# Start-up reordered: first input statistics, variance work and half-tile normalisation moved ahead of the Vector rounds, with fewer Exp table preloads

A Trainium2 kernel in raw Bass, reviewed for correctness before it was run.

## The reference

~~~python
import numpy as np
import jax
import jax.numpy as jnp
def _softmax(x, axis=-1):
    return jax.nn.softmax(x, axis=axis)
def _gelu(x):
    return jax.nn.gelu(x, approximate=True)
def _silu(x):
    return jax.nn.silu(x)
def _sigmoid(x):
    return jax.nn.sigmoid(x)
def _layernorm(x, axis=-1, eps=1e-05):
    m = jnp.mean(x, axis=axis, keepdims=True)
    v = jnp.var(x, axis=axis, keepdims=True)
    return (x - m) / jnp.sqrt(v + eps)
def _scatter_add(tgt, idx, src, axis=0):
    return tgt.at[idx].add(src)
def _segment_sum(src, seg, n):
    return jax.ops.segment_sum(src, seg, n)
kernel_name = 'mk_seq_preln_d1_jaxref_r8_0ba1be'
def setup_inputs(seed: int=0):
    np.random.seed(seed)
    _w = jnp.asarray
    def _L0_attn_setup():
        import jax, jax.numpy as jnp
        import numpy as np
        LN_EPS = 1e-05
        WKV_EPS = 1e-08
        def _layernorm(x, g, b):
            mu = jnp.mean(x, axis=-1, keepdims=True)
            var = jnp.mean((x - mu) ** 2, axis=-1, keepdims=True)
            return (x - mu) * jax.lax.rsqrt(var + LN_EPS) * g + b
        def _time_mix(xn, Wr, Ww, Wk, Wv, Wo, time_decay):
            r = jax.nn.sigmoid(jnp.einsum('bsd,ed->bse', xn, Wr))
            w = -jnp.exp(jnp.einsum('bsd,ed->bse', xn, Ww))
            k = jnp.einsum('bsd,ed->bse', xn, Wk)
            v = jnp.einsum('bsd,ed->bse', xn, Wv)
            ewk = jnp.exp(w + k)
            decay = jnp.exp(time_decay)
            def step(carry, inp):
                num, den = carry
                e, vt = inp
                num = decay * num + e * vt
                den = decay * den + e
                wkv = num / (den + WKV_EPS)
                return ((num, den), wkv)
            B, S, D = xn.shape
            init = (jnp.zeros((B, D), xn.dtype), jnp.zeros((B, D), xn.dtype))
            (num_f, den_f), wkv = jax.lax.scan(step, init, (jnp.swapaxes(ewk, 0, 1), jnp.swapaxes(v, 0, 1)))
            wkv = jnp.swapaxes(wkv, 0, 1)
            out = jnp.einsum('bsd,ed->bse', r * wkv, Wo)
            final_state = jnp.stack([num_f, den_f], axis=1)
            return (out, final_state)
        def _channel_mix(xn, Wkey, Wval, Wrec):
            k = jnp.einsum('bsd,fd->bsf', xn, Wkey)
            k = jnp.square(jax.nn.relu(k))
            v = jnp.einsum('bsf,df->bsd', k, Wval)
            r = jax.nn.sigmoid(jnp.einsum('bsd,ed->bse', xn, Wrec))
            return r * v
        def _reference_tuple_inner(x, ln1_g, ln1_b, ln2_g, ln2_b, Wr, Ww, Wk, Wv, Wo, time_decay, time_first, Wkey, Wval, Wrec):
            tm, new_state = _time_mix(_layernorm(x, ln1_g, ln1_b), Wr, Ww, Wk, Wv, Wo, time_decay)
            x = x + tm
            x = x + _channel_mix(_layernorm(x, ln2_g, ln2_b), Wkey, Wval, Wrec)
            return (x, new_state)
        key = jax.random.key(seed)
        ks = jax.random.split(key, 16)
        B, S, D, F = (4, 256, 128, 512)
        xavier_d = float(np.sqrt(6.0 / (D + D)))
        xavier_df = float(np.sqrt(6.0 / (D + F)))
        u = lambda k, sh, s: jax.random.uniform(k, sh, jnp.float32, -s, s)
        return {'x': jax.random.normal(ks[0], (B, S, D), jnp.float32), 'ln1_g': jnp.ones((D,), jnp.float32), 'ln1_b': jnp.zeros((D,), jnp.float32), 'ln2_g': jnp.ones((D,), jnp.float32), 'ln2_b': jnp.zeros((D,), jnp.float32), 'Wr': u(ks[1], (D, D), xavier_d), 'Ww': u(ks[2], (D, D), xavier_d), 'Wk': u(ks[3], (D, D), xavier_d), 'Wv': u(ks[4], (D, D), xavier_d), 'Wo': u(ks[5], (D, D), xavier_d), 'time_decay': jax.random.uniform(ks[6], (D,), jnp.float32, -1.0, 0.0), 'time_first': jax.random.uniform(ks[7], (D,), jnp.float32, -1.0, 1.0), 'Wkey': u(ks[8], (F, D), xavier_df), 'Wval': u(ks[9], (D, F), xavier_df), 'Wrec': u(ks[10], (D, D), xavier_d)}
    _L0_attn_in = _L0_attn_setup()
    def _L0_ffn_setup():
        import jax, jax.numpy as jnp
        import numpy as np
        B, S, H = (2, 256, 128)
        N, F, SF, K = (16, 128, 512, 1)
        key = jax.random.key(seed)
        ks = jax.random.split(key, 7)
        std = 0.02
        return {'hidden_states': jax.random.normal(ks[0], (B, S, H), dtype=jnp.float32), 'router_w': jax.random.normal(ks[1], (N, H), dtype=jnp.float32) * std, 'gate_up_proj': jax.random.normal(ks[2], (N, H, 2 * F), dtype=jnp.float32) * std, 'down_proj': jax.random.normal(ks[3], (N, F, H), dtype=jnp.float32) * std, 'shared_gate_w': jax.random.normal(ks[4], (SF, H), dtype=jnp.float32) * std, 'shared_up_w': jax.random.normal(ks[5], (SF, H), dtype=jnp.float32) * std, 'shared_down_w': jax.random.normal(ks[6], (H, SF), dtype=jnp.float32) * std}
    _L0_ffn_in = _L0_ffn_setup()
    _d = {'L0_attn_x': _L0_attn_in['x'], 'L0_attn_ln1_g': _L0_attn_in['ln1_g'], 'L0_attn_ln1_b': _L0_attn_in['ln1_b'], 'L0_attn_ln2_g': _L0_attn_in['ln2_g'], 'L0_attn_ln2_b': _L0_attn_in['ln2_b'], 'L0_attn_Wr': _L0_attn_in['Wr'], 'L0_attn_Ww': _L0_attn_in['Ww'], 'L0_attn_Wk': _L0_attn_in['Wk'], 'L0_attn_Wv': _L0_attn_in['Wv'], 'L0_attn_Wo': _L0_attn_in['Wo'], 'L0_attn_time_decay': _L0_attn_in['time_decay'], 'L0_attn_time_first': _L0_attn_in['time_first'], 'L0_attn_Wkey': _L0_attn_in['Wkey'], 'L0_attn_Wval': _L0_attn_in['Wval'], 'L0_attn_Wrec': _L0_attn_in['Wrec'], 'L0_ffn_router_w': _L0_ffn_in['router_w'], 'L0_ffn_gate_up_proj': _L0_ffn_in['gate_up_proj'], 'L0_ffn_down_proj': _L0_ffn_in['down_proj'], 'L0_ffn_shared_gate_w': _L0_ffn_in['shared_gate_w'], 'L0_ffn_shared_up_w': _L0_ffn_in['shared_up_w'], 'L0_ffn_shared_down_w': _L0_ffn_in['shared_down_w']}
    _x0 = _d['L0_attn_x']
    _d['L0_attn_x'] = jax.random.normal(jax.random.fold_in(jax.random.key(seed), 1), (16, 512, 128), dtype=_x0.dtype)
    del _x0
    return _d
def reference(L0_attn_x, L0_attn_ln1_g, L0_attn_ln1_b, L0_attn_ln2_g, L0_attn_ln2_b, L0_attn_Wr, L0_attn_Ww, L0_attn_Wk, L0_attn_Wv, L0_attn_Wo, L0_attn_time_decay, L0_attn_time_first, L0_attn_Wkey, L0_attn_Wval, L0_attn_Wrec, L0_ffn_router_w, L0_ffn_gate_up_proj, L0_ffn_down_proj, L0_ffn_shared_gate_w, L0_ffn_shared_up_w, L0_ffn_shared_down_w):
    def _L0_attn_ref(x, ln1_g, ln1_b, ln2_g, ln2_b, Wr, Ww, Wk, Wv, Wo, time_decay, time_first, Wkey, Wval, Wrec):
        import jax, jax.numpy as jnp
        import numpy as np
        LN_EPS = 1e-05
        WKV_EPS = 1e-08
        def _layernorm(x, g, b):
            mu = jnp.mean(x, axis=-1, keepdims=True)
            var = jnp.mean((x - mu) ** 2, axis=-1, keepdims=True)
            return (x - mu) * jax.lax.rsqrt(var + LN_EPS) * g + b
        def _time_mix(xn, Wr, Ww, Wk, Wv, Wo, time_decay):
            r = jax.nn.sigmoid(jnp.einsum('bsd,ed->bse', xn, Wr))
            w = -jnp.exp(jnp.einsum('bsd,ed->bse', xn, Ww))
            k = jnp.einsum('bsd,ed->bse', xn, Wk)
            v = jnp.einsum('bsd,ed->bse', xn, Wv)
            ewk = jnp.exp(w + k)
            decay = jnp.exp(time_decay)
            def step(carry, inp):
                num, den = carry
                e, vt = inp
                num = decay * num + e * vt
                den = decay * den + e
                wkv = num / (den + WKV_EPS)
                return ((num, den), wkv)
            B, S, D = xn.shape
            init = (jnp.zeros((B, D), xn.dtype), jnp.zeros((B, D), xn.dtype))
            (num_f, den_f), wkv = jax.lax.scan(step, init, (jnp.swapaxes(ewk, 0, 1), jnp.swapaxes(v, 0, 1)))
            wkv = jnp.swapaxes(wkv, 0, 1)
            out = jnp.einsum('bsd,ed->bse', r * wkv, Wo)
            final_state = jnp.stack([num_f, den_f], axis=1)
            return (out, final_state)
        def _channel_mix(xn, Wkey, Wval, Wrec):
            k = jnp.einsum('bsd,fd->bsf', xn, Wkey)
            k = jnp.square(jax.nn.relu(k))
            v = jnp.einsum('bsf,df->bsd', k, Wval)
            r = jax.nn.sigmoid(jnp.einsum('bsd,ed->bse', xn, Wrec))
            return r * v
        def _reference_tuple_inner(x, ln1_g, ln1_b, ln2_g, ln2_b, Wr, Ww, Wk, Wv, Wo, time_decay, time_first, Wkey, Wval, Wrec):
            tm, new_state = _time_mix(_layernorm(x, ln1_g, ln1_b), Wr, Ww, Wk, Wv, Wo, time_decay)
            x = x + tm
            x = x + _channel_mix(_layernorm(x, ln2_g, ln2_b), Wkey, Wval, Wrec)
            return (x, new_state)
        return _reference_tuple_inner(x, ln1_g, ln1_b, ln2_g, ln2_b, Wr, Ww, Wk, Wv, Wo, time_decay, time_first, Wkey, Wval, Wrec)[0]
    def _L0_ffn_ref(hidden_states, router_w, gate_up_proj, down_proj, shared_gate_w, shared_up_w, shared_down_w):
        import jax, jax.numpy as jnp
        import numpy as np
        B, S, H = (2, 256, 128)
        N, F, SF, K = (16, 128, 512, 1)
        b, s, h = hidden_states.shape
        hidden = hidden_states.reshape(-1, h)
        t = hidden.shape[0]
        logits = hidden @ router_w.T
        top_vals, top_idx = jax.lax.top_k(logits, K)
        scores = jnp.full_like(logits, -jnp.inf)
        scores = scores.at[jnp.arange(t)[:, None], top_idx].set(top_vals)
        scores = jax.nn.sigmoid(scores.astype(jnp.float32)).astype(hidden.dtype)
        routed_in = hidden[None, :, :] * scores.T[:, :, None]
        gate_up = jnp.einsum('nth,nhf->ntf', routed_in, gate_up_proj)
        gate, up = jnp.split(gate_up, 2, axis=-1)
        routed_out = jnp.einsum('ntf,nfh->nth', up * jax.nn.silu(gate), down_proj)
        expert_sum = routed_out.sum(axis=0)
        shared = jax.nn.silu(hidden @ shared_gate_w.T) * (hidden @ shared_up_w.T) @ shared_down_w.T
        return (shared + expert_sum).reshape(b, s, h)
    x = L0_attn_x
    x = x + _L0_attn_ref(_layernorm(x, axis=-1), L0_attn_ln1_g, L0_attn_ln1_b, L0_attn_ln2_g, L0_attn_ln2_b, L0_attn_Wr, L0_attn_Ww, L0_attn_Wk, L0_attn_Wv, L0_attn_Wo, L0_attn_time_decay, L0_attn_time_first, L0_attn_Wkey, L0_attn_Wval, L0_attn_Wrec)
    x = x + _L0_ffn_ref(_layernorm(x, axis=-1), L0_ffn_router_w, L0_ffn_gate_up_proj, L0_ffn_down_proj, L0_ffn_shared_gate_w, L0_ffn_shared_up_w, L0_ffn_shared_down_w)
    return x
_drawn_inputs = setup_inputs
def setup_inputs(seed=0):
    import zlib
    import numpy as np
    out = dict(_drawn_inputs(seed))
    spreads = {'L0_attn_ln1_g': (1.0, 0.2),
     'L0_attn_ln1_b': (0.0, 0.287),
     'L0_attn_ln2_g': (1.0, 0.2),
     'L0_attn_ln2_b': (0.0, 0.343)}
    factors = {'L0_ffn_router_w': 8.0,
     'L0_ffn_gate_up_proj': 8.0,
     'L0_ffn_down_proj': 8.0,
     'L0_ffn_shared_gate_w': 8.0,
     'L0_ffn_shared_up_w': 8.0,
     'L0_ffn_shared_down_w': 8.0}
    for name, (base, spread) in spreads.items():
        noise = np.random.default_rng([zlib.crc32(name.encode()), seed]).standard_normal(out[name].shape)
        drawn = base * np.exp(spread * noise) if base else spread * noise
        out[name] = jnp.asarray(drawn.astype(out[name].dtype))
    for name, factor in factors.items():
        out[name] = (out[name] * factor).astype(out[name].dtype)
    return out
~~~

## The kernel before

This version passed the check below.

Parts that the change does not touch are left out, as marked.

~~~python
from contextlib import ExitStack
import numpy as np
import concourse.bass as bass
from concourse import mybir
FP32 = mybir.dt.float32
BF16 = mybir.dt.bfloat16
I32 = mybir.dt.int32
U32 = mybir.dt.uint32
ALU = mybir.AluOpType
ACT = mybir.ActivationFunctionType
AX = mybir.AxisListType.X
PE_ENGINE, SP_ENGINE, ACT_ENGINE = mybir.EngineType.PE, mybir.EngineType.SP, mybir.EngineType.Activation
P = 128
B, S, D = 16, 512, 128
F = 512
NE, EF, SF = 16, 128, 512
NTOK = B * S
T = S
G = T // P
NT = NTOK // T
HALF = T // 2
LN_EPS, WKV_EPS = 1e-5, 1e-8
ROW = 2 * D + 1
EW = 2 * EF + D
REGION = NTOK + P
FILL_ROW = NE * REGION
NS = NTOK // P + NE
NP = NS // 2
RING = 12
PACK = 5
WORDS = NS // PACK
NO_TOKEN = 1 << 20
XR, HR = 4, NT
A_TILES, B_TILES, C_TILES = (0, 1, 2, 3, 4, 5, 6, 7, 8, 9, 10, 11, 12, 13, 14), (8,), (13, 14, 15)
LATE = [(0, 1), (1, 1), (2, 1), (3, 1), (4, 1), (5, 1), (6, 1), (7, 1), (9, 1), (10, 1), (11, 1), (12, 1), (13, 1), (14, 1), (15, 0), (15, 1)]
N_LATE = len(LATE)
MAIN = {}
# ... lines 38 to 42 left out
MAIN_COLS = _at
VEC = {n: i for i, n in enumerate(("g1", "b1", "g2", "b2", "decay"))}
PER = dict(
    agA=2, pA=3, xn1tok=1, xn0=1, T1=1, xn1T=1, Wp=1, Kp=1, Rp=1, Vp=1, ew=1, z=1, e=1, er1=2, ev=1,
    den=1, num=1, q=1, rq0=1, p0=1, p1=1, rq2=1, p2=1, TM2=1, p3=1, a=1,
    agC=2, pC=2, an=1, xa=1, T2=1, xn2T=1, K0=1, kr0=1, k20=1, VAL0=1, K1=1, kr1=1, k21=1, VAL1=1, K2=1,
# ... lines 49 to 56 left out
WHO = {}
for _n in ("G0", "U0", "sg0", "ac0", "G1", "U1", "sg1", "ac1", "D1", "base"):
    WHO[_n] = A_TILES
for _n in ("hG0", "hU0", "hsg0", "hac0", "hD0", "hG1", "hU1", "hsg1", "hac1", "hD1", "hbase"):
    WHO[_n] = B_TILES
for _n in ("cG0", "cU0", "csg0", "cac0", "cD0", "cG1", "cU1", "csg1", "cac1", "cD1", "cbase"):
    WHO[_n] = C_TILES
SLOT_SEMS = ("xT6", "xhT", "xw", "xGU", "xsg", "xact", "xDN", "xy")
# ... lines 65 to 67 left out
for _n in ("lG", "lU", "lsg", "lac", "lD", "lsh"):
    WHO[_n] = range(len(C_TILES), N_LATE)
def program(nc, x, w_main, w_exp, vecs, out):
    sorted_rows = nc.dram_tensor("sorted_rows", [FILL_ROW + P, ROW], FP32)
    sorted_ap = sorted_rows.ap()
    x_tiles = x.rearrange("(t g p) d -> t p g d", p=P, g=G)
    with ExitStack() as ctx:
        def sb(name, cols, dt=FP32):
            return ctx.enter_context(nc.sbuf_tensor(name, [P] + (list(cols) if isinstance(cols, tuple) else [cols]), dt))
        def ring(name, n, cols=T, dt=FP32):
            return [sb(f"{name}{i}", cols, dt) for i in range(n)]
        s = {n: ctx.enter_context(nc.semaphore(n)) for n in PER}
        for n in ("w_in0", "w_in1", "w_in2", "w_in3", "v_in", "fill_out", "xout11", "const_p", "const_d", "decay_s", "tab", "tab_mm",
                  *(f"x_in{i}" for i in range(XR)), *(f"scat{i}" for i in range(3)),
                  *(f"{n}{i}" for n in ("xr_in", "xout") for i in range(8)), "tl_out", "tl_add", "tl_in"):
            s[n] = ctx.enter_context(nc.semaphore(n))
        def wait(eng, name, t, k=None):
            of = WHO.get(name, range(NT))
            count = sum(1 for u in of if u <= t)
            if count:
                eng.wait_ge(s[name], (count - 1) * PER[name] + (PER[name] if k is None or t not in of else k))
        wm = sb("wm", MAIN_COLS)
        wexp = sb("wexp", NE * EW)
        vec = sb("vec", len(VEC))
        ident = sb("ident", P)
# ... lines 93 to 95 left out
        decay = sb("decay", T)
        half8 = sb("half8", (2, G))
        rev = sb("rev", (G, NE))
        region = sb("region", NE)
# ... lines 100 to 110 left out
        shared = sb("shared", 8 * 2 * ROW)
        xin = [shared[:, i * T:(i + 1) * T] for i in range(XR)]
        xn0 = [shared[:, (XR + i) * T:(XR + i + 1) * T] for i in range(4)]
        xn1tok, xn1T, ew, e, er = (ring(n, 2) for n in ("xn1tok", "xn1T", "ew", "e", "er"))
        ev, den, num, q = (ring(n, 2) for n in ("ev", "den", "num", "q"))
        a, an, xn2T, th, rv, h = (ring(n, 2) for n in ("a", "an", "xn2T", "th", "rv", "h"))
# ... lines 117 to 119 left out
        sgC, actC = ev, den
        late_to = xn1tok + xn1T + ew + kr[0:2]
        rows = ring("rows", 3, (G, ROW))
        xr = [shared[:, i * 2 * ROW:(i + 1) * 2 * ROW].rearrange("p (j c) -> p j c", j=2) for i in range(8)]
        xr = (xr + [rows[i // 2][:, i % 2 * 2:i % 2 * 2 + 2, :] for i in range(4)])[:RING]
        stA, stC, stE = (ring(n, 2, (G, 6)) for n in ("stA", "stC", "stE"))
        mvA, mvC, mvE = (ring(n, 3, (G, 2)) for n in ("mvA", "mvC", "mvE"))
        smA = ring("smA", 3, (6, G))
        smC, smE = ring("smC", 3, (2, G)), ring("smE", 3, (4, G))
        mx, ths, sc, cm, posf = (ring(n, 2, G) for n in ("mx", "ths", "sc", "cm", "posf"))
# ... lines 130 to 145 left out
        XW = len(xw)
        bank = [ctx.enter_context(nc.psum_tensor(f"bank{i}", [P, T], FP32)) for i in range(8)]
        ACC, SMALL = bank[0], bank[1]
        KE_BANK = [bank[2], bank[3], bank[4], bank[5]]
        REC_B, W_B, K_B, R_B, V_B = bank[2], bank[2], bank[3], bank[4], bank[5]
        T4_B, T1_B, TM_B, T2_B = bank[6], bank[6], bank[7], bank[7]
        XT6_B, XGU_B, XDN_B = bank[6], [bank[4], bank[7]], [bank[5], bank[1]]
        LG = SMALL[:, 0:G * NE].rearrange("p (g e) -> p g e", e=NE)
        RK5 = SMALL[:, G * NE:(2 * G + 1) * NE].rearrange("p (g e) -> p g e", e=NE)
        RK, TOT = RK5[:, 0:G, :], RK5[:, G, :]
        TAB = SMALL
# ... lines 157 to 161 left out
        def flat(tile):
            return tile[:, :, :].rearrange("p g e -> p (g e)")
        def sh_of(u):
            return late_to[u // 2][:, u % 2 * HALF:(u % 2 + 1) * HALF]
        def base_of(t):
            return rows[t % 3][:, :, D + 1:ROW]
        ROUNDS = 23
        def at_round(n):
            return lambda behind, of=range(NT): [n - behind] if n - behind in of else []
        TAB_ROWS = 15
        ACT_STORES = 4
        SP_LOADS, GP_LOADS = [u for u in range(0, N_LATE, 2) if u % 6 != 4], [u for u in range(0, N_LATE, 2) if u % 6 == 4]
        HALF_TILE = 10
        WARM_FIRST, WARM_BEFORE, WARM_BEHIND = 20, (8, 12), 4
        FULL_SLOTS = NTOK // P - NE
        FILL_PAIRS = range(4, 4 + NE)
        FIRST_LATE = len(C_TILES)
        STEPS_BEFORE, LATE_TURN, LATE_AFTER = 4, 4, 12
        GU_BEHIND, DN_BEHIND = 1, 3
        W_BEHIND = GU_BEHIND - 1
        TURNS = NP + DN_BEHIND
        def pair(m, behind):
            return [m - behind] if 0 <= m - behind < NP else []
        def two_pairs(m):
            return [m] if m < NP and m % 2 == 0 else []
        def late_order():
            order = [(FIRST_LATE, 0), (FIRST_LATE, 1)]
# ... lines 189 to 191 left out
        def late_bank(u, step):
            n = 2 * (u - FIRST_LATE) + step
            return (bank[6], bank[7]) if n == 0 else (bank[4], bank[5]) if n == 1 else (bank[2], bank[3])
        def late_steps(m):
            steps = late_order()[STEPS_BEFORE:]
            if m < 2:
                return steps[m:m + 1]
            if m >= NP:
                last, at_ = steps[len(steps) - LATE_AFTER:], m - NP
                return last[at_:at_ + 1] if m < TURNS - 1 else last[at_:]
            between = steps[2:len(steps) - LATE_AFTER]
            return [step for i, step in enumerate(between) if LATE_TURN + i * (NP - LATE_TURN) // len(between) == m]
# ... lines 204 to 207 left out
        LOADED = 16
# ... lines 209 to 214 left out
        def loaded(k):
            i, lap = k % RING, k // RING + 1
            return (f"xr_in{i}", 32 * lap) if i < 8 else (f"x_in{i - 8}", 16 * (NT // XR) + 32 * lap)
        def stored(k):
            i, lap, none = k % RING, k // RING + 1, 16 if k == NP - 1 else 0
            if i < 8:
                return f"xout{i}", 32 * lap - none
            if i == 11:
                return "xout11", 32 * lap - none
            return f"scat{i - 8}", 16 * G * len(range(i - 8, NT, 3)) + 32 * lap - none
        def stores(k):
            return range(2) if k < NP - 1 else range(1)
        def late_act(u):
            return actB if u % 2 else actC
        def late_sg(u):
            return sgB if u % 2 else sgC
# ... lines 231 to 259 left out
        def _(sp):
            cut = MAIN["Wkey"][0]
            cut2 = MAIN["router"][0]
            def load_x(t):
                wait(sp, "xa", t - XR)
                sp.dma_start(by_group(xin[t % XR]), x_tiles[t]).then_inc(s[f"x_in{t % XR}"], 16)
            load_x(0)
            sp.dma_start(vec[:, :], vecs).then_inc(s["v_in"], 16)
            load_x(1)
            sp.dma_start(wm[:, 0:cut], w_main[:, 0:cut]).then_inc(s["w_in0"], 16)
            load_x(2)
            sp.dma_start(wm[:, cut:cut2], w_main[:, cut:cut2]).then_inc(s["w_in1"], 16)
            load_x(3)
            sp.dma_start(wm[:, cut2:], w_main[:, cut2:]).then_inc(s["w_in2"], 16)
            sp.wait_ge(s["const_d"], 4)
            sp.dma_start(sorted_ap[FILL_ROW:FILL_ROW + P, :], filler[:, :]).then_inc(s["fill_out"], 16)
            for t in range(XR, NT):
                load_x(t)
                if t == XR:
                    for n in range(2):
                        part = slice(n * NE // 2 * EW, (n + 1) * NE // 2 * EW)
                        sp.dma_start(wexp[:, part], w_exp[:, part]).then_inc(s["w_in3"], 16)
            sp.wait_ge(s["tab"], TAB_ROWS + 2)
            first_rows = list(entries(SP_ENGINE, row_i, 0, FILL_ROW, LOADED))
            sp.wait_ge(s["fill_out"], 16)
            for t in range(NT - 3, NT):
                wait_scattered(sp, t)
            for k in range(NP):
# ... lines 288 to 290 left out
                if k in FILL_PAIRS:
                    sp.dma_start(sorted_ap[bass.ds(tails[k - FILL_PAIRS[0]], P), :], filler[:, :]).then_inc(s["fill_out"], 16)
                if k == FULL_SLOTS // 2:
                    sp.wait_ge(s["fill_out"], 16 * (NE + 1))
                if at_ == 0 and k:
                    first_rows[:] = entries(SP_ENGINE, row_i, 2 * k, FILL_ROW, LOADED)
# ... lines 297 to 305 left out
        def _(pe):
# ... lines 307 to 334 left out
            def warm(count):
                for _ in range(count):
                    mm(ACC[:, 0:P], ident[:, :], ident[:, :], start=True, stop=True)
            pe.wait_ge(s["const_p"], 2)
            warm(WARM_FIRST)
            pe.wait_ge(s["const_p"], 6)
            def table_rows():
                pe.wait_ge(s["tab"], TAB_ROWS)
                mm(TAB[0:1, 0:P], rowm[:, :], ident[:, :], start=True, stop=True)
                mm(TAB[0:1, P:P + WORDS], eidc[:, :], place[:, :], start=True, stop=True).then_inc(s["tab_mm"], 1)
            def late_step(u, step):
                tile, half = LATE[u]
# ... lines 347 to 367 left out
            def one_round(n):
                at = at_round(n)
                for t in at(1):
                    if t == 1:
                        warm(WARM_BEFORE[0])
                    wait(pe, "xn1tok", t)
                    wait(pe, "hT", t - 4)
                    wait(pe, "xn1T", t - 1)
                    if t == 0:
                        pe.wait_ge(s["const_d"], HALF_TILE)
                    transposes(T1_B, xn1tok[t % 2], "T1")
                    if t < 2:
# ... lines 380 to 403 left out
                for t in at(3):
                    wait(pe, "xn2T", t)
                    if t == 0:
                        pe.wait_ge(s["w_in1"], 16)
                    wait(pe, "hsg0", t - 2)
                    wait(pe, "sg0", t - 2)
# ... lines 410 to 435 left out
                for t in at(1):
                    wait(pe, "xn1T", t)
                    if t == 0:
                        pe.wait_ge(s["w_in0"], 16)
                    wait(pe, "th", t - 2)
                    wait(pe, "ew", t - 1)
# ... lines 442 to 507 left out
                for t in at(4, A_TILES):
                    wait(pe, "hT", t)
                    if t == 0:
                        pe.wait_ge(s["w_in2"], 16)
                    wait(pe, "csg0", t - 1)
                    wait(pe, "th", t + 1)
# ... lines 514 to 598 left out
        def _(act_e):
            af = nc.scalar.activation
            act_e.wait_ge(s["v_in"], 16)
            af(decay1[:, :], V("decay"), ACT.Exp).then_inc(s["decay_s"], 1)
            act_e.wait_ge(s["const_p"], 6)
            words = []
            def load_words():
                late_step(FIRST_LATE, 0)
                act_e.wait_ge(s["tab"], TAB_ROWS + 3)
                words.extend(entries(ACT_ENGINE, eid_i, 0, NE ** PACK - 1, WORDS))
            def late_step(u, step):
# ... lines 610 to 619 left out
            def one_round(n):
# ... lines 621 to 627 left out
                    wait(act_e, "sc", t - 2)
                    af(ths[t % 2][:, :], mx[t % 2][:, :], ACT.Tanh, scale=0.5).then_inc(s["ths"], 1)
                for t in at(7, C_TILES):
                    if t == C_TILES[-1]:
                        load_words()
                    wait(act_e, "cD1", t)
                    wait(act_e, "Vp", t + 3)
                    wait(act_e, "e", t + 3)
                    af(sh_of(t - C_TILES[0]), ACC[:, 0:HALF], ACT.Copy).then_inc(s["cbase"], 1)
                for t in at(2):
                    wait(act_e, "pA", t)
                    wait(act_e, "T1", t - 2)
                    for g in range(G if t else 2):
                        ins = af(grp(xn1tok[t % 2], g), grp(xin[t % XR], g), ACT.Identity, bias=smA[t % 3][:, 5, g:g + 1],
                                 scale=smA[t % 3][:, 4, g:g + 1])
                    ins.then_inc(s["xn1tok"], 1)
                for t in at(4):
                    wait(act_e, "T2", t)
                    af(xn2T[t % 2][:, :], T2_B[:, :], ACT.Identity, bias=V("b2"), scale=V("g2")).then_inc(s["xn2T"], 1)
                for t in at(6, A_TILES):
                    wait(act_e, "G1", t)
                    wait(act_e, "ac1", t - 1)
                    af(sgA[1][:, :], bank[4][:, :], ACT.Silu).then_inc(s["sg1"], 1)
                for t in at(6, B_TILES):
                    wait(act_e, "hG0", t)
# ... lines 653 to 670 left out
                    af(kr[1][:, :], KE_BANK[1][:, :], ACT.Relu).then_inc(s["kr1"], 1)
                    wait(act_e, "REC", t)
                    wait(act_e, "rv", t - 2)
                    af(th[t % 2][:, :], REC_B[:, :], ACT.Tanh, scale=0.5).then_inc(s["th"], 1)
                for t in at(5):
                    wait(act_e, "pE", t)
                    wait(act_e, "T4", t - 2)
                    for g in range(G):
                        ins = af(grp(h[t % 2], g), base_of(t)[:, g, :], ACT.Identity, bias=smE[t % 3][:, 3, g:g + 1],
                                 scale=smE[t % 3][:, 1, g:g + 1])
                    ins.then_inc(s["h"], 1)
                for t in at(2):
                    if t:
                        nc.scalar.preload_act_table(ACT.Exp)
                    wait(act_e, "Wp", t)
                    wait(act_e, "e", t - 2)
                    af(ew[t % 2][:, :], W_B[:, :], ACT.Exp).then_inc(s["ew"], 1)
                for t in at(4):
                    wait(act_e, "K3", t)
                    wait(act_e, "k23", t - 1)
                    af(kr[3][:, :], KE_BANK[3][:, :], ACT.Relu).then_inc(s["kr3"], 1)
                    wait(act_e, "kr0", t)
                    wait(act_e, "VAL0", t - 1)
                    af(k2[0][:, :], kr[0][:, :], ACT.Square).then_inc(s["k20"], 1)
                for t in at(6, C_TILES):
                    wait(act_e, "cG0", t)
                    wait(act_e, "num", t + 3)
                    af(sgC[0][:, :], bank[2][:, :], ACT.Silu).then_inc(s["csg0"], 1)
                for t in at(5):
                    wait(act_e, "T4", t)
                    af(hT[t % HR][:, :], T4_B[:, :], ACT.Copy).then_inc(s["hT"], 1)
                for t in at(2):
                    if t:
                        nc.scalar.preload_act_table(ACT.Exp)
                    wait(act_e, "z", t)
                    af(e[t % 2][:, :], ew[t % 2][:, :], ACT.Exp).then_inc(s["e"], 1)
                for t in at(4):
                    wait(act_e, "kr2", t)
                    wait(act_e, "VAL2", t - 1)
                    af(k2[2][:, :], kr[2][:, :], ACT.Square).then_inc(s["k22"], 1)
                for t in at(2):
                    wait(act_e, "Rp", t)
                    wait(act_e, "q", t - 2)
                    af(er[t % 2][:, :], R_B[:, :], ACT.Exp, scale=-1.0).then_inc(s["er1"], 1)
                for t in at(4):
                    wait(act_e, "kr1", t)
# ... lines 717 to 721 left out
                for t in at(6, C_TILES):
                    wait(act_e, "cG1", t)
                    wait(act_e, "num", t + 3)
                    af(sgC[1][:, :], bank[4][:, :], ACT.Silu).then_inc(s["csg1"], 1)
                for t in at(5, A_TILES):
                    wait(act_e, "G0", t)
                    wait(act_e, "ac0", t - 1)
                    af(sgA[0][:, :], bank[2][:, :], ACT.Silu).then_inc(s["sg0"], 1)
            for n in range(ROUNDS):
                one_round(n)
            act_e.wait_ge(s["w_in3"], 32)
            wait(act_e, "T1", NT)
            wait(act_e, "Vp", NT)
# ... lines 735 to 753 left out
        def _(dve):
            v = nc.vector
            nconst = [0]
            def const(ins):
                nconst[0] += 1
                ins.then_inc(s["const_d"], 1)
                dve.wait_ge(s["const_d"], nconst[0])
            const(v.memset(half8[:, :, :], -0.5))
            const(v.memset(decay[:, :], 0.0))
            const(v.memset(filler[:, :], 0.0))
            const(v.memset(filler[:, D:D + 1].bitcast(I32), NO_TOKEN))
            def bn_stats_of(st, src, done):
                for g in range(G):
                    ins = v.bn_stats(st[:, g, :], src(g))
                ins.then_inc(s[done], 1)
            def bn_aggr_of(mv, st, done):
                for g in range(G):
                    ins = v.bn_aggr(mv[:, g, :], st[:, g, :])
                ins.then_inc(s[done], 1)
            def normed(dst, src, mv, rs, done):
                for g in range(G):
                    ins = v.tensor_scalar(grp(dst, g), src(g), mv[:, g, 0:1], rs[:, g:g + 1], ALU.subtract, ALU.mult)
                ins.then_inc(s[done], 1)
            def consts():
                for j in range(PACK):
                    ins = v.memset(place16[:, :, j], float(NE ** j))
                const(ins)
                dve.wait_ge(s["const_p"], 6)
                const(v.tensor_scalar(region0[:, :], col_no[:, :], float(REGION), None, ALU.mult))
                const(v.tensor_copy(region[:, :], region0[:, :]))
                const(v.tensor_scalar(part_row0[:, :], col_no[:, :], float(REGION // P - 1), float(-FILL_ROW // P), ALU.mult, ALU.add))
                const(v.tensor_scalar(part_eid[:, :], col_no[:, :], float(-NE), None, ALU.add))
            def half_tile():
                wait(dve, "pA", 0, 2)
                for g in range(2, G):
                    ins = v.tensor_scalar(grp(xn1tok[0], g), grp(xin[0], g), mvA[0][:, g, 0:1], smA[0][:, 4, g:g + 1],
                                          ALU.subtract, ALU.mult)
                const(ins)
            def more_consts():
                for g in range(G):
                    ins = v.tensor_scalar(rev[:, g, :], col_no[:, :], -1.0, float(NE), ALU.mult, ALU.add)
                const(ins)
                const(v.tensor_tensor(place4[:, :, :], place16[:, :, :], ident[:, 0:NS].rearrange("p (w k) -> p w k", k=PACK), ALU.mult))
                const(v.reduce_sum(place[:, :], place4[:, :, :], AX))
                dve.wait_ge(s["decay_s"], 1)
                const(v.tensor_scalar(decay[:, :], decay[:, :], decay1[:, 0:1], None, ALU.add))
            ntab = [0]
            def tab(ins):
                ntab[0] += 1
                ins.then_inc(s["tab"], 1)
                dve.wait_ge(s["tab"], ntab[0])
            def tables():
                wait(dve, "reg", NT - 1)
                tab(v.tensor_tensor(cnt_i[:, :], region[:, :], region0[:, :], ALU.subtract))
                tab(v.tensor_scalar(nsl_i[:, :], cnt_i[:, :], P.bit_length() - 1, None, ALU.logical_shift_right))
                tab(v.tensor_copy(nsl[:, :], nsl_i[:, :]))
                tab(v.tensor_tensor_scan(cum[:, :], one16[:, :], nsl[:, :], 0.0, ALU.mult, ALU.add))
                tab(v.tensor_tensor(behind[:, :], slot_p[:, :], cum[:, NE - 1:NE], ALU.subtract))
                tab(v.tensor_tensor(part_row[:, :], nsl[:, :], part_row0[:, :], ALU.add))
                tab(v.tensor_scalar(sums[:, 0, :], cum[:, :], slot_p[:, 0:1], None, ALU.is_le))
                tab(v.scalar_tensor_tensor(sums[:, 1, :], cum[:, :], slot_p[:, 0:1], nsl[:, :], ALU.is_le, ALU.mult))
                tab(v.scalar_tensor_tensor(sums[:, 2, :], col_no[:, :], behind[:, 0:1], part_row[:, :], ALU.is_equal, ALU.mult))
                tab(v.scalar_tensor_tensor(sums[:, 3, :], col_no[:, :], behind[:, 0:1], part_eid[:, :], ALU.is_equal, ALU.mult))
                tab(v.reduce_sum(sum4[:, :], sums[:, :, :], AX))
                tab(v.tensor_scalar(local[:, :], sum4[:, 1:2], -1.0, slot_p[:, 0:1], ALU.mult, ALU.add))
                tab(v.scalar_tensor_tensor(rowq[:, :], sum4[:, 0:1], float(REGION // P), local[:, :], ALU.mult, ALU.add))
                tab(v.tensor_scalar(rowm[:, :], rowq[:, :], sum4[:, 2:3], float(FILL_ROW // P), ALU.add, ALU.min))
                tab(v.tensor_scalar(eidc[:, :], sum4[:, 0:1], sum4[:, 3:4], float(NE - 1), ALU.add, ALU.min))
                assert ntab[0] == TAB_ROWS
                tab(v.tensor_copy(tail_i[:, :], region[:, :]))
            def row_tables():
                dve.wait_ge(s["tab_mm"], 1)
                tab(v.tensor_scalar(row_i[0:1, :], TAB[0:1, 0:NS], float(P), None, ALU.mult))
                tab(v.tensor_copy(eid_i[0:1, :], TAB[0:1, P:P + WORDS]))
            def one_round(n):
                at = at_round(n)
                for t in at(6):
                    wait(dve, "posf", t)
                    wait_scattered(dve, t - 3)
                    v.tensor_copy(posi[t % 3][:, :], posf[t % 2][:, :]).then_inc(s["posi"], 1)
                for t in at(2):
                    wait(dve, "Kp", t)
                    wait(dve, "ew", t)
                    v.tensor_tensor(ew[t % 2][:, :], K_B[:, :], ew[t % 2][:, :], ALU.subtract).then_inc(s["z"], 1)
                for t in at(6):
                    wait(dve, "prk", t)
                    v.tensor_tensor(region[:, :], TOT, region[:, :], ALU.add).then_inc(s["reg"], 1)
# ... lines 841 to 853 left out
                for t in at(3):
# ... lines 855 to 858 left out
                    v.tensor_tensor(a[t % 2][:, :], TM_B[:, :], xn0[t % 4][:, :], ALU.add).then_inc(s["a"], 1)
                    wait(dve, "a", t)
                    bn_stats_of(stC[t % 2], lambda g: grp(a[t % 2], g), "agC")
                for t in at(6, B_TILES):
                    wait(dve, "hsg1", t)
                    wait(dve, "hU1", t)
                    v.tensor_tensor(actB[1][:, :], sgB[1][:, :], bank[5][:, :], ALU.mult).then_inc(s["hac1"], 1)
                for t in at(3):
                    wait(dve, "agC", t, 1)
                    wait(dve, "pC", t - 3)
                    bn_aggr_of(mvC[t % 3], stC[t % 2], "agC")
                for t in at(0):
                    dve.wait_ge(s[f"x_in{t % XR}"], 16 * (t // XR + 1))
                    wait(dve, "agA", t - 2)
                    bn_stats_of(stA[t % 2], lambda g: grp(xin[t % XR], g), "agA")
                    wait(dve, "agA", t, 1)
                    wait(dve, "pA", t - 3)
                    wait(dve, "xn1tok", t - 3)
                    bn_aggr_of(mvA[t % 3], stA[t % 2], "agA")
                for t in at(6, B_TILES):
                    wait(dve, "hD1", t)
                    v.tensor_tensor(base_of(t)[:, 2:4, :], by_group(ACC)[:, 2:4, :],
                                    base_of(t)[:, 2:4, :], ALU.add).then_inc(s["hbase"], 1)
                for t in at(2):
                    wait(dve, "e", t)
                    wait(dve, "q", t - 2)
                    v.tensor_tensor_scan(den[t % 2][:, :], decay[:, :], e[t % 2][:, :], 0.0, ALU.mult, ALU.add).then_inc(s["den"], 1)
                for t in at(5):
                    wait(dve, "LG", t)
                    wait(dve, "ths", t - 2)
                    v.reduce_max(mx[t % 2][:, :], LG, AX).then_inc(s["mx"], 1)
                for t in at(3):
                    wait(dve, "pC", t)
                    wait(dve, "T2", t - 2)
                    normed(an[t % 2], lambda g: grp(a[t % 2], g), mvC[t % 3], smC[t % 3][:, 1, :], "an")
                for t in at(2):
                    wait(dve, "e", t)
# ... lines 896 to 910 left out
                for t in at(2):
# ... lines 912 to 914 left out
                    v.scalar_tensor_tensor(q[t % 2][:, :], den[t % 2][:, :], WKV_EPS, er[t % 2][:, :], ALU.add, ALU.mult).then_inc(s["q"], 1)
                for t in at(5, A_TILES):
                    wait(dve, "sg0", t)
                    wait(dve, "U0", t)
                    v.tensor_tensor(actA[0][:, :], sgA[0][:, :], bank[3][:, :], ALU.mult).then_inc(s["ac0"], 1)
                for t in at(4):
# ... lines 921 to 928 left out
                    wait(dve, "x2", t)
                    bn_stats_of(stE[t % 2], lambda g: base_of(t)[:, g, :], "agE")
                    wait(dve, "agE", t, 1)
                    wait(dve, "pE", t - 3)
                    wait(dve, "h", t - 3)
                    bn_aggr_of(mvE[t % 3], stE[t % 2], "agE")
                for t in at(2):
                    wait(dve, "q", t)
                    v.reciprocal(grp(q[t % 2], 1), grp(q[t % 2], 1))
                for t in at(5, B_TILES):
                    wait(dve, "hsg0", t)
                    wait(dve, "hU0", t)
                    v.tensor_tensor(actB[0][:, :], sgB[0][:, :], bank[3][:, :], ALU.mult).then_inc(s["hac0"], 1)
                for t in at(5, A_TILES):
                    wait(dve, "sg1", t)
                    wait(dve, "U1", t)
# ... lines 945 to 955 left out
                for t in at(5):
                    wait(dve, "RK", t)
                    wait(dve, "reg", t - 1)
                    v.tensor_tensor(prk[t % 2][:, :, :], RK, region[:, :].unsqueeze(1).to_broadcast([P, G, NE]), ALU.add).then_inc(s["prk"], 1)
                    wait(dve, "prk", t)
                    v.tensor_tensor(pmk[t % 2][:, :, :], prk[t % 2][:, :, :], oh[t % 2][:, :, :], ALU.mult).then_inc(s["pmk"], 1)
                    wait(dve, "pmk", t)
                    v.reduce_sum(posf[t % 2][:, :], pmk[t % 2][:, :, :], AX).then_inc(s["posf"], 1)
                for t in at(5, A_TILES):
                    wait(dve, "D1", t)
                    v.tensor_tensor(base_of(t)[:, 0:2, :], by_group(ACC)[:, 0:2, :],
                                    base_of(t)[:, 0:2, :], ALU.add).then_inc(s["base"], 1)
            for n in range(ROUNDS):
                one_round(n)
                if n == 1:
                    consts()
                    half_tile()
                    more_consts()
            def late_step(u, step):
                if step < 2:
                    wait(dve, "lsg", u, step + 1)
                    wait(dve, "lU", u, step + 1)
                    wait(dve, "lD", u - 2, step + 1)
                    if u < FIRST_LATE + 2:
                        wait(dve, f"cD{step}", NT)
                        wait(dve, f"hD{step}", NT)
                    v.tensor_tensor(late_act(u)[step][:, :], late_sg(u)[step][:, :], late_bank(u, step)[1][:, :], ALU.mult).then_inc(s["lac"], 1)
            for u, step in late_order()[:STEPS_BEFORE]:
                late_step(u, step)
            def one_turn(m):
# ... lines 986 to 1008 left out
        def _(gp):
            g_ = nc.gpsimd
            np_ = [0]
            def const(ins):
                np_[0] += 1
                ins.then_inc(s["const_p"], 1)
                gp.wait_ge(s["const_p"], np_[0])
            g_.memset(ident[:, :], 0.0)
            g_.memset(ones_b[:, :], 1.0)
# ... lines 1018 to 1026 left out
            const(g_.tensor_copy(col_no[:, :], col_i[:, :]))
            gp.wait_ge(s["const_d"], 1)
            def rstd(sm, mv, name, t):
                g_.tensor_scalar(sm[:, 0, :], mv[:, :, 1], 1.0, LN_EPS, ALU.mult, ALU.add).then_inc(s[name], 1)
                wait(gp, name, t, 1)
                g_.tensor_tensor(sm[:, 1, :], sm[:, 0, :], half8[:, 0, :], ALU.pow).then_inc(s[name], 1)
            def one_round(n):
                at = at_round(n)
                for t in at(2):
                    wait(gp, "agA", t)
                    wait(gp, "xn0", t - 3)
                    wait(gp, "xn1tok", t - 3)
                    sm = smA[t % 3]
                    if t == 0:
                        g_.tensor_scalar(sm[:, 0, :], mvA[t % 3][:, :, 0], -1.0, 0.0, ALU.mult, ALU.add)
                        g_.tensor_scalar(sm[:, 2, :], mvA[t % 3][:, :, 1], 1.0 + LN_EPS, LN_EPS * LN_EPS, ALU.mult, ALU.add).then_inc(s["pA"], 1)
                        wait(gp, "pA", t, 1)
                        g_.tensor_tensor(sm[:, 4, :], sm[:, 2, :], half8[:, 0, :], ALU.pow).then_inc(s["pA"], 1)
                        wait(gp, "pA", t, 2)
                        g_.tensor_tensor(sm[:, 5, :], sm[:, 0, :], sm[:, 4, :], ALU.mult).then_inc(s["pA"], 1)
                        const(g_.tensor_scalar(sm[:, 1, :], mvA[t % 3][:, :, 1], 1.0, LN_EPS, ALU.mult, ALU.add))
                        const(g_.tensor_tensor(sm[:, 3, :], sm[:, 1, :], half8[:, 0, :], ALU.pow))
                    else:
                        g_.tensor_scalar(sm[:, 0, :], mvA[t % 3][:, :, 0], -1.0, 0.0, ALU.mult, ALU.add)
                        g_.tensor_scalar(sm[:, 1, :], mvA[t % 3][:, :, 1], 1.0, LN_EPS, ALU.mult, ALU.add)
                        g_.tensor_scalar(sm[:, 2, :], mvA[t % 3][:, :, 1], 1.0 + LN_EPS, LN_EPS * LN_EPS, ALU.mult, ALU.add).then_inc(s["pA"], 1)
                        wait(gp, "pA", t, 1)
                        g_.tensor_tensor(sm[:, 3:5, :], sm[:, 1:3, :], half8[:, :, :], ALU.pow).then_inc(s["pA"], 1)
                        wait(gp, "pA", t, 2)
                        g_.tensor_tensor(sm[:, 5, :], sm[:, 0, :], sm[:, 4, :], ALU.mult).then_inc(s["pA"], 1)
                for t in at(5):
                    wait_scattered(gp, t - 3)
# ... lines 1059 to 1070 left out
                for t in at(6):
                    wait(gp, "agE", t)
                    wait(gp, "h", t - 3)
                    sm = smE[t % 3]
                    g_.tensor_scalar(sm[:, 2, :], mvE[t % 3][:, :, 0], -1.0, 0.0, ALU.mult, ALU.add)
                    rstd(sm, mvE[t % 3], "pE", t)
                    wait(gp, "pE", t, 2)
                    g_.tensor_tensor(sm[:, 3, :], sm[:, 2, :], sm[:, 1, :], ALU.mult).then_inc(s["pE"], 1)
                for t in at(4):
                    wait(gp, "num", t)
# ... lines 1081 to 1087 left out
                for t in at(3):
                    wait(gp, "pA", t)
                    wait(gp, "a", t - 4)
                    for g in range(G):
                        ins = g_.tensor_scalar(grp(xn0[t % 4], g), grp(xin[t % XR], g), smA[t % 3][:, 0, g:g + 1], smA[t % 3][:, 3, g:g + 1],
                                               ALU.add, ALU.mult)
                    ins.then_inc(s["xn0"], 1)
                for t in at(5):
                    wait(gp, "a", t)
                    g_.tensor_tensor(xa[t % 3][:, :], xin[t % XR][:, :], a[t % 2][:, :], ALU.add).then_inc(s["xa"], 1)
                for t in at(4):
                    wait(gp, "agC", t)
# ... lines 1100 to 1139 left out
_OUTS = [((NTOK, D), "float32")]
def kernel(**inputs):
# ... lines 1142 to 1163 left out
    args = [nc.dram_tensor(k, v.shape, mybir.dt.from_np(v.dtype), kind="ExternalInput").ap() for k, v in arrays.items()]
    args.append(nc.dram_tensor("out", (NTOK, D), FP32, kind="ExternalOutput").ap())
# ... lines 1166 to 1169 left out
~~~

## The change

The change shortens the path from the first x tile to the first transposes. The Vector engine now takes the statistics of tiles 0 to 3 before its rounds begin, computes tile 0's negated mean and variance term itself under a new semaphore `var0`, and normalises three of the four groups of tile 0 instead of two. The constants needed only later are built after that, with `HALF_TILE` lowered to 5 to match. On the Scalar engine, Exp table preloads are kept only in rounds where a Silu came before.

~~~diff
--- before.py
+++ after.py
@@ -76,9 +76,9 @@
             return ctx.enter_context(nc.sbuf_tensor(name, [P] + (list(cols) if isinstance(cols, tuple) else [cols]), dt))
         def ring(name, n, cols=T, dt=FP32):
             return [sb(f"{name}{i}", cols, dt) for i in range(n)]
         s = {n: ctx.enter_context(nc.semaphore(n)) for n in PER}
-        for n in ("w_in0", "w_in1", "w_in2", "w_in3", "v_in", "fill_out", "xout11", "const_p", "const_d", "decay_s", "tab", "tab_mm",
+        for n in ("w_in0", "w_in1", "w_in2", "w_in3", "v_in", "fill_out", "xout11", "const_p", "const_d", "decay_s", "tab", "tab_mm", "var0",
                   *(f"x_in{i}" for i in range(XR)), *(f"scat{i}" for i in range(3)),
                   *(f"{n}{i}" for n in ("xr_in", "xout") for i in range(8)), "tl_out", "tl_add", "tl_in"):
             s[n] = ctx.enter_context(nc.semaphore(n))
         def wait(eng, name, t, k=None):
@@ -170,9 +170,10 @@
             return lambda behind, of=range(NT): [n - behind] if n - behind in of else []
         TAB_ROWS = 15
         ACT_STORES = 4
         SP_LOADS, GP_LOADS = [u for u in range(0, N_LATE, 2) if u % 6 != 4], [u for u in range(0, N_LATE, 2) if u % 6 == 4]
-        HALF_TILE = 10
+        HALF_TILE = 5
+        EARLY_STATS = 4
         WARM_FIRST, WARM_BEFORE, WARM_BEHIND = 20, (8, 12), 4
         FULL_SLOTS = NTOK // P - NE
         FILL_PAIRS = range(4, 4 + NE)
         FIRST_LATE = len(C_TILES)
@@ -636,9 +637,9 @@
                     af(sh_of(t - C_TILES[0]), ACC[:, 0:HALF], ACT.Copy).then_inc(s["cbase"], 1)
                 for t in at(2):
                     wait(act_e, "pA", t)
                     wait(act_e, "T1", t - 2)
-                    for g in range(G if t else 2):
+                    for g in range(G if t else 1):
                         ins = af(grp(xn1tok[t % 2], g), grp(xin[t % XR], g), ACT.Identity, bias=smA[t % 3][:, 5, g:g + 1],
                                  scale=smA[t % 3][:, 4, g:g + 1])
                     ins.then_inc(s["xn1tok"], 1)
                 for t in at(4):
@@ -679,9 +680,9 @@
                         ins = af(grp(h[t % 2], g), base_of(t)[:, g, :], ACT.Identity, bias=smE[t % 3][:, 3, g:g + 1],
                                  scale=smE[t % 3][:, 1, g:g + 1])
                     ins.then_inc(s["h"], 1)
                 for t in at(2):
-                    if t:
+                    if t - 4 in A_TILES:
                         nc.scalar.preload_act_table(ACT.Exp)
                     wait(act_e, "Wp", t)
                     wait(act_e, "e", t - 2)
                     af(ew[t % 2][:, :], W_B[:, :], ACT.Exp).then_inc(s["ew"], 1)
@@ -699,10 +700,8 @@
                 for t in at(5):
                     wait(act_e, "T4", t)
                     af(hT[t % HR][:, :], T4_B[:, :], ACT.Copy).then_inc(s["hT"], 1)
                 for t in at(2):
-                    if t:
-                        nc.scalar.preload_act_table(ACT.Exp)
                     wait(act_e, "z", t)
                     af(e[t % 2][:, :], ew[t % 2][:, :], ACT.Exp).then_inc(s["e"], 1)
                 for t in at(4):
                     wait(act_e, "kr2", t)
@@ -784,9 +783,9 @@
                 const(v.tensor_scalar(part_row0[:, :], col_no[:, :], float(REGION // P - 1), float(-FILL_ROW // P), ALU.mult, ALU.add))
                 const(v.tensor_scalar(part_eid[:, :], col_no[:, :], float(-NE), None, ALU.add))
             def half_tile():
                 wait(dve, "pA", 0, 2)
-                for g in range(2, G):
+                for g in range(1, G):
                     ins = v.tensor_scalar(grp(xn1tok[0], g), grp(xin[0], g), mvA[0][:, g, 0:1], smA[0][:, 4, g:g + 1],
                                           ALU.subtract, ALU.mult)
                 const(ins)
             def more_consts():
@@ -824,8 +823,20 @@
             def row_tables():
                 dve.wait_ge(s["tab_mm"], 1)
                 tab(v.tensor_scalar(row_i[0:1, :], TAB[0:1, 0:NS], float(P), None, ALU.mult))
                 tab(v.tensor_copy(eid_i[0:1, :], TAB[0:1, P:P + WORDS]))
+            def stats_of_x(t):
+                dve.wait_ge(s[f"x_in{t % XR}"], 16 * (t // XR + 1))
+                wait(dve, "agA", t - 2)
+                bn_stats_of(stA[t % 2], lambda g: grp(xin[t % XR], g), "agA")
+                wait(dve, "agA", t, 1)
+                wait(dve, "pA", t - 3)
+                wait(dve, "xn1tok", t - 3)
+                bn_aggr_of(mvA[t % 3], stA[t % 2], "agA")
+            def first_variance():
+                wait(dve, "agA", 0)
+                v.tensor_scalar(smA[0][:, 2, :], mvA[0][:, :, 1], 1.0 + LN_EPS, LN_EPS * LN_EPS, ALU.mult, ALU.add).then_inc(s["var0"], 1)
+                v.tensor_scalar(smA[0][:, 0, :], mvA[0][:, :, 0], -1.0, 0.0, ALU.mult, ALU.add).then_inc(s["var0"], 1)
             def one_round(n):
                 at = at_round(n)
                 for t in at(6):
                     wait(dve, "posf", t)
@@ -867,15 +878,10 @@
                     wait(dve, "agC", t, 1)
                     wait(dve, "pC", t - 3)
                     bn_aggr_of(mvC[t % 3], stC[t % 2], "agC")
                 for t in at(0):
-                    dve.wait_ge(s[f"x_in{t % XR}"], 16 * (t // XR + 1))
-                    wait(dve, "agA", t - 2)
-                    bn_stats_of(stA[t % 2], lambda g: grp(xin[t % XR], g), "agA")
-                    wait(dve, "agA", t, 1)
-                    wait(dve, "pA", t - 3)
-                    wait(dve, "xn1tok", t - 3)
-                    bn_aggr_of(mvA[t % 3], stA[t % 2], "agA")
+                    if t >= EARLY_STATS:
+                        stats_of_x(t)
                 for t in at(6, B_TILES):
                     wait(dve, "hD1", t)
                     v.tensor_tensor(base_of(t)[:, 2:4, :], by_group(ACC)[:, 2:4, :],
                                     base_of(t)[:, 2:4, :], ALU.add).then_inc(s["hbase"], 1)
@@ -964,14 +970,18 @@
                 for t in at(5, A_TILES):
                     wait(dve, "D1", t)
                     v.tensor_tensor(base_of(t)[:, 0:2, :], by_group(ACC)[:, 0:2, :],
                                     base_of(t)[:, 0:2, :], ALU.add).then_inc(s["base"], 1)
+            stats_of_x(0)
+            first_variance()
+            stats_of_x(1)
+            half_tile()
+            consts()
+            more_consts()
+            for t in range(2, EARLY_STATS):
+                stats_of_x(t)
             for n in range(ROUNDS):
                 one_round(n)
-                if n == 1:
-                    consts()
-                    half_tile()
-                    more_consts()
             def late_step(u, step):
                 if step < 2:
                     wait(dve, "lsg", u, step + 1)
                     wait(dve, "lU", u, step + 1)
@@ -1037,13 +1047,12 @@
                     wait(gp, "xn0", t - 3)
                     wait(gp, "xn1tok", t - 3)
                     sm = smA[t % 3]
                     if t == 0:
-                        g_.tensor_scalar(sm[:, 0, :], mvA[t % 3][:, :, 0], -1.0, 0.0, ALU.mult, ALU.add)
-                        g_.tensor_scalar(sm[:, 2, :], mvA[t % 3][:, :, 1], 1.0 + LN_EPS, LN_EPS * LN_EPS, ALU.mult, ALU.add).then_inc(s["pA"], 1)
-                        wait(gp, "pA", t, 1)
-                        g_.tensor_tensor(sm[:, 4, :], sm[:, 2, :], half8[:, 0, :], ALU.pow).then_inc(s["pA"], 1)
+                        gp.wait_ge(s["var0"], 1)
+                        g_.tensor_tensor(sm[:, 4, :], sm[:, 2, :], half8[:, 0, :], ALU.pow).then_inc(s["pA"], 2)
                         wait(gp, "pA", t, 2)
+                        gp.wait_ge(s["var0"], 2)
                         g_.tensor_tensor(sm[:, 5, :], sm[:, 0, :], sm[:, 4, :], ALU.mult).then_inc(s["pA"], 1)
                         const(g_.tensor_scalar(sm[:, 1, :], mvA[t % 3][:, :, 1], 1.0, LN_EPS, ALU.mult, ALU.add))
                         const(g_.tensor_tensor(sm[:, 3, :], sm[:, 1, :], half8[:, 0, :], ALU.pow))
                     else:
~~~

## The check

The check is the build for the chip, then a run in the instruction-level simulator with its race detector on. The run must end, and the outputs must be finite and agree with the reference within bounds. The ways it can end:

A. it passes
B. a data race: two accesses to the same memory (SBUF, PSUM or DRAM) that nothing orders, a PSUM bank conflict among them
C. a semaphore race: a wait that different increments can meet, or an increment or clear that is not ordered with a wait and can change what the wait sees
D. deadlock or hang: instructions wait on each other for ever, whether the build finds the cycle, the simulator stops, or the run times out
E. NaN or inf turns up in an output or on the way
F. wrong values: finite, but they differ from the reference by more than the check allows
G. a read of memory that was never written or still holds another tile's data, or an access out of bounds
H. the build refuses the kernel: no space, an operand or instruction that the hardware rules do not allow, or a check of the builder such as low-precision accumulation
I. the chip stops the program with an error

## The review, before the run

**Semaphore counts**
- `const_d`: four memsets come first, then `half_tile()` makes 5, which matches `HALF_TILE = 5`. `consts()` brings it to 10 and `more_consts()` to 14, the same total as before. SP's wait for 4 still covers `filler`.
- `agA`: tiles 0 to 3 give 2, 4, 6, 8 in tile order. The guard `t >= EARLY_STATS` prevents a repeat.
- `pA` for tile 0: one increment of 2, then one of 1, for a total of 3. The DVE wait for 2 therefore means that `sm[:, 4, :]` is ready. A compute increment of 2 is unusual here, since the visible code uses 1; a builder refusal is a small risk.
- `var0`: two ordered DVE increments. GpSimd waits for 1 before reading column 2 and for 2 before reading column 0.

**Deadlock**
- GpSimd's tile 0 work needs `agA` 2 and `var0` 2, both raised before DVE blocks in `half_tile`.
- `stats_of_x(3)` needs `x_in3`, `pA` 3 and `xn1tok` 1. SP issues the first four loads without a wait that blocks, and ACT's block for tile 0 waits only for `pA` 3. No cycle is found.

**`xn1tok[0]`**
- ACT writes group 0 and DVE writes groups 1 to 3. PE waits for `xn1tok` and `const_d` 5. ACT's rewrite at tile 2 waits for `T1`. Safe.

**`stA` and `smA`**
- `stA[0]` is reused at tile 2 behind `agA` 2.
- GpSimd rewrites `smA[0]` at tile 3 behind `agA` 8, `xn0` and `xn1tok`. DVE's reads in `half_tile` precede `agA` 8. Safe.

**Exp tables**
- Silu, Tanh and Relu run in the visible code with no preload, so tables are loaded where needed. Dropping preloads should change only timing.

**`mvA[0]`: the least trusted place**
- The ring has three entries, so tile 3 overwrites tile 0's statistics. The writer is `bn_aggr_of(mvA[t % 3], stA[t % 2], "agA")` in `stats_of_x(3)`. Its guards are `wait(dve, "pA", t - 3)`, i.e. `pA` ≥ 3, and `xn1tok` ≥ 1.
- For later tiles, every GpSimd read of `mvA` precedes the last `pA` increment. For tile 0 it does not. GpSimd raises `pA` to 3 on the `sm[:, 5, :]` multiply and only then issues `const(g_.tensor_scalar(sm[:, 1, :], mvA[t % 3][:, :, 1], 1.0, LN_EPS, ...))`. That read signals `const_p` 7.
- DVE's prologue waits only for `const_p` 6. ACT's `xn1tok` follows `pA` 3, so it carries nothing about the later read. `x_in3`, `decay_s`, `const_d` and `var0` do not carry it either.
- In the old code, tile 3's statistics ran in round 3, after the `at(3)` block for tile 0. That block reads `xn0[0]`, so it must wait for `xn0`, although the wait itself is in left-out lines. GpSimd raises `xn0` after both trailing constants, which ordered the read by accident.
- Hoisting `stats_of_x(3)` before the rounds removes that edge. The read by GpSimd and the write by DVE are now unordered. The Trainium skill's architecture overview says engines run independently and order only through semaphores.
- In time, the four-element read probably finishes well before DVE has worked through the constants and tile 2, so wrong numbers are unlikely. A detector that follows semaphore order should still report it. Waiting for `const_p` 7 before that aggregate, or raising the last `pA` after the read, would close it.

**Numerics**
- The variance expression is unchanged and only its engine moved. Group 1 now uses subtract-multiply instead of scale-bias, a rounding difference.

Chances: A 0.13, B 0.73, C 0.03, D 0.03, E 0.01, F 0.01, G 0.01, H 0.04, I 0.01.

Forecast: B

## The result

The version failed with a data race.

~~~text
RaceCondition: Single-core race (core 0)
WRITE(mvA0) without proper synchronization with prior op READ(mvA0) which is Pool instruction #18, but this WRITE is only synchronized with Pool instructions through #17.
Prior Instruction I-8522 :  PL TensorScalarPtr out=[dt.float32@smA0_set+4:[[24, 128], [1, 4]]] in=[dt.float32@mvA0_set+1:[[8, 128], [2, 4]], 1, 0.00001] op0=AluOpType.mult reverse0=False op1=AluOpType.add reverse1=False apply_transpose=False is_tensor_scalar_addr=False is_scalar_tensor_tensor=False is_tensor_tensor_scan=False negate_second_output=False  update:S[const_p]++1
Current Instruction I-6311 : DVE BNStatsAggregate wait:S[xn1tok]>=1 out=[dt.float32@mvA0_set:[[8, 128], [1, 2]]] in=[dt.float32@stA1_set:[[24, 128], [1, 6]]] 
~~~

## The repair

A later version passed the same check. Against the failing version:

~~~diff
--- before.py
+++ after.py
@@ -830,18 +830,19 @@
                 bn_stats_of(stA[t % 2], lambda g: grp(xin[t % XR], g), "agA")
                 wait(dve, "agA", t, 1)
                 wait(dve, "pA", t - 3)
                 wait(dve, "xn1tok", t - 3)
                 bn_aggr_of(mvA[t % 3], stA[t % 2], "agA")
             def first_variance():
                 wait(dve, "agA", 0)
                 v.tensor_scalar(smA[0][:, 2, :], mvA[0][:, :, 1], 1.0 + LN_EPS, LN_EPS * LN_EPS, ALU.mult, ALU.add).then_inc(s["var0"], 1)
                 v.tensor_scalar(smA[0][:, 0, :], mvA[0][:, :, 0], -1.0, 0.0, ALU.mult, ALU.add).then_inc(s["var0"], 1)
+                v.tensor_scalar(smA[0][:, 1, :], mvA[0][:, :, 1], 1.0, LN_EPS, ALU.mult, ALU.add).then_inc(s["var0"], 1)
             def one_round(n):
                 at = at_round(n)
                 for t in at(6):
                     wait(dve, "posf", t)
                     wait_scattered(dve, t - 3)
                     v.tensor_copy(posi[t % 3][:, :], posf[t % 2][:, :]).then_inc(s["posi"], 1)
                 for t in at(2):
                     wait(dve, "Kp", t)
                     wait(dve, "ew", t)
@@ -1047,19 +1048,19 @@
                     wait(gp, "xn0", t - 3)
                     wait(gp, "xn1tok", t - 3)
                     sm = smA[t % 3]
                     if t == 0:
                         gp.wait_ge(s["var0"], 1)
                         g_.tensor_tensor(sm[:, 4, :], sm[:, 2, :], half8[:, 0, :], ALU.pow).then_inc(s["pA"], 2)
                         wait(gp, "pA", t, 2)
                         gp.wait_ge(s["var0"], 2)
                         g_.tensor_tensor(sm[:, 5, :], sm[:, 0, :], sm[:, 4, :], ALU.mult).then_inc(s["pA"], 1)
-                        const(g_.tensor_scalar(sm[:, 1, :], mvA[t % 3][:, :, 1], 1.0, LN_EPS, ALU.mult, ALU.add))
+                        gp.wait_ge(s["var0"], 3)
                         const(g_.tensor_tensor(sm[:, 3, :], sm[:, 1, :], half8[:, 0, :], ALU.pow))
                     else:
                         g_.tensor_scalar(sm[:, 0, :], mvA[t % 3][:, :, 0], -1.0, 0.0, ALU.mult, ALU.add)
                         g_.tensor_scalar(sm[:, 1, :], mvA[t % 3][:, :, 1], 1.0, LN_EPS, ALU.mult, ALU.add)
                         g_.tensor_scalar(sm[:, 2, :], mvA[t % 3][:, :, 1], 1.0 + LN_EPS, LN_EPS * LN_EPS, ALU.mult, ALU.add).then_inc(s["pA"], 1)
                         wait(gp, "pA", t, 1)
                         g_.tensor_tensor(sm[:, 3:5, :], sm[:, 1:3, :], half8[:, :, :], ALU.pow).then_inc(s["pA"], 1)
                         wait(gp, "pA", t, 2)
                         g_.tensor_tensor(sm[:, 5, :], sm[:, 0, :], sm[:, 4, :], ALU.mult).then_inc(s["pA"], 1)
~~~

## Which parts matter

Each of these was run through the same check:

- only the part of the repair at lines 839 to 839 (from `def one_round(n):`) of the failing version: failed with a data race ("RaceCondition: Single-core race (core 0) / WRITE(smA0) without proper synchronization with prior op WRITE(smA0) which is DVE instruction #15, but this WRITE is only synchronized with DVE instructions through #14. / Prior Instruction I-6249 : DVE TensorScalarPtr out=[dt.float32@smA0_set+4:[[24, 128], [1, 4]]] in=[dt.float32@mvA0_set+1:[[8, 128], [2, 4]], 1, 0.00001] op0=AluOpType.mult reverse0=False op1=AluOpType.add reverse1=False apply_transpose=False is_tensor_scalar_addr=False is_scalar_tensor_tensor=False is_tensor_tensor_scan=False negate_second_out")
- only the part of the repair at lines 1056 to 1056 (from `const(g_.tensor_scalar(sm[:, 1, :], mvA[t % 3][:, :, 1], 1.0, LN_EPS, `) of the failing version: deadlocked ("DeadlockException: Deadlock detected! / simulate(): machine quiescent with 15 timeline(s) still parked — deadlock: /   core 0 I-4044: parked on SemWait { wait: SyncWait { sync_type: semaphore, id: 101, ant_name: Some("pA"), wait_mode: sem_ge_imm, wait_value: Some(6), wait_reg: None }, receive_overhead_ns: 8 }")

## Why

**The fault.** In `stats_of_x`, tile 3 writes `mvA[0]`, because `mvA` has three entries and `3 % 3` is 0. The guards before that write are `wait(dve, "pA", t - 3)` and `wait(dve, "xn1tok", t - 3)`, which come to `pA` ≥ 3 and `xn1tok` ≥ 1.

On GpSimd, tile 0 raises `pA` by 2 with the pow into `sm[:, 4, :]` and by 1 with the multiply into `sm[:, 5, :]`. So `pA` can stand at 3 before GpSimd has run `const(g_.tensor_scalar(sm[:, 1, :], mvA[t % 3][:, :, 1], 1.0, LN_EPS, ALU.mult, ALU.add))`. That instruction still reads `mvA[0]`, and it raises only `const_p`.

ACT's `xn1tok` for tile 0 follows `pA` 3, so it says nothing about the read. The only `const_p` wait on the Vector engine in this stretch is for 6, in `consts()`, and the tool shows that it does not cover the read.

**The message.** The reported write waits on `S[xn1tok]>=1` and goes from `stA1` to `mvA0`. Entry 1 of `stA`, entry 0 of `mvA` and a wait value of 1 together mean `t` = 3. It writes elements 0 and 1 of `mvA0`. The Pool read takes elements 1, 3, 5 and 7, so they meet at element 1.

The read is Pool #18 and the write is covered through #17. In code order, #17 is the multiply that brings `pA` to 3.

**Why it appeared now.** The read and the insufficient `pA` guard both existed before, and that version passed. There the statistics of tile 3 ran in round 3, after the `at(3)` block that reads `xn0[0]`. GpSimd writes `xn0[0]` after both trailing constants. The wait for `xn0` is among the left-out lines, but a shown path covers the read too: earlier in round 3 the Vector engine waits for `ew` of tile 1, which ACT raises after its wait for `pA` 6, and GpSimd brings `pA` to 6 after both trailing constants. Calling `stats_of_x(3)` ahead of the rounds took the write out from behind these waits.

**The repair.** It has two halves, and the runs show that neither works alone.

- The new `tensor_scalar` in `first_variance()` computes `smA[0][:, 1, :]` on the Vector engine. The read of `mvA0` now stands ahead of the later write in the same queue, with the Vector engine's own waits for `agA` between them, and it raises `var0` to 3.
- On GpSimd, the reading instruction is replaced by `gp.wait_ge(s["var0"], 3)`, which orders the new write before the pow that consumes it.

With only the first half, GpSimd still writes `sm[:, 1, :]` after waiting for `var0` ≥ 2. Counting four memsets, four `bn_stats`, four `bn_aggr` and three `tensor_scalar`, the new instruction is DVE #15. The tool reports a write to `smA0` covered only through #14. Its current instruction is cut off, but the GpSimd write of column 1 fits.

With only the second half, `first_variance()` raises `var0` twice and GpSimd waits for 3. In GpSimd's order that wait stands after the multiply that brings `pA` to 3 and before the tile 1 block that would bring it to 6. GpSimd never reaches that block, so the instruction parked on `pA` ≥ 6 waits for ever. The message does not name the engine, but ACT's wait for tile 1 fits; DVE's wait in `stats_of_x(4)` has the same value, yet the Vector engine would stop before it, in round 3, at its waits for `Kp` and `ew` of tile 1.

Together they cure the fault: GpSimd no longer reads `mvA[0]` for tile 0, so the tile 3 write has no earlier GpSimd read of it left to race with. The lowered `HALF_TILE`, the new split of the half tile and the dropped Exp preloads are untouched by the repair and play no part.

**Not settled.** No run shows whether the values were ever wrong. Waiting for the read's `const_p` increment before the tile 3 aggregate should also order the pair (not run).

## On a chip

Nothing in the failing code orders the Vector write after the GpSimd read on a chip either; the Trainium skill's architecture overview says engines run in parallel, synchronise only through semaphores, and that unsynchronised access to the same memory is a real hazard. If the write won, `sm[:, 1, :]` would hold a variance term of tile 3 and the `xn0` of tile 0 would be scaled wrongly. The code puts a long run of Vector work before the write, so this looks unlikely in time, but no chip run is shown.

## The review in hindsight

The review named the cause and chose the right letter. The step that decided it was checking what `pA` ≥ 3 proves for each tile: "For later tiles, every GpSimd read of `mvA` precedes the last `pA` increment. For tile 0 it does not." It then went through other semaphores, `xn1tok`, `const_p` 6, `x_in3`, `decay_s`, `const_d` and `var0`, and found that none carries the late read.

It also asked what had ordered the pair before the move, and pointed to the `xn0` dependence in round 3, saying openly that the wait is in left-out lines.

The tool's pair is the one it predicted, down to `bn_aggr` in `stats_of_x(3)` against the `sm[:, 1, :]` instruction. Its two suggested fixes were not run; the actual repair moved the read to the Vector engine instead.

## What to carry to other kernels

When work is hoisted earlier on one engine, list every wait it used to stand behind and ask which buffers those waits protected, including waits placed there for other data. For each ring entry that is written again, check that the semaphore guarding the rewrite is raised after the last read, in every branch; a special case for the first tile may read again after its final increment. When an operation moves to another engine, its consumer must be ordered after it on the new engine, by a new wait if none already there covers it: here one half of the repair alone raced and the other alone deadlocked.
